# A change to a kernel

A Trainium2 kernel in raw Bass. Each change is traced through the code before it is run; then its result is given, and at the end why.

## The inputs

From the reference program:

~~~python
kernel_name = 'mk_decoder_postln_d4_seqx_r8_3918d8'
~~~

The reference program's inputs, by name, type and shape:

~~~text
x: float32 [8, 128, 256]
ctx_2048: float32 [8, 128, 256]
mask_BxS2_bk0: bool [8, 128]
L0_attn_w_qkv: float32 [3072, 256]
L0_attn_w_proj: float32 [256, 2048]
L0_xattn_Wq: float32 [512, 256]
L0_xattn_Wk: float32 [256, 64]
L0_xattn_Wv: float32 [256, 64]
L0_xattn_Wsk: float32 [256, 64]
L0_xattn_Wsv: float32 [256, 64]
L0_xattn_Wo: float32 [256, 256]
L0_ffn_weight: float32 [256, 256]
L0_ffn_lora_A: float32 [8, 16, 256]
L0_ffn_lora_B: float32 [8, 256, 16]
L0_ffn_router_w: float32 [8, 256]
L1_attn_Wq: float32 [256, 2048]
L1_attn_Wk: float32 [256, 2048]
L1_attn_Wv: float32 [256, 2048]
L1_attn_Wo: float32 [2048, 256]
L1_attn_lambda_init: float32 [16]
L1_xattn_gamma: float32 []
L1_ffn_gate_w: float32 [32, 256]
L1_ffn_Wg: float32 [32, 256, 96]
L1_ffn_Wu: float32 [32, 256, 96]
L1_ffn_Wd: float32 [32, 96, 256]
L1_ffn_cWg: float32 [16, 256, 128]
L1_ffn_cWu: float32 [16, 256, 128]
L1_ffn_cWd: float32 [16, 128, 256]
L2_attn_Wq: float32 [256, 256]
L2_attn_bq: float32 [256]
L2_attn_Wk: float32 [256, 256]
L2_attn_bk: float32 [256]
L2_attn_Wv: float32 [256, 256]
L2_attn_bv: float32 [256]
L2_attn_Wo: float32 [256, 256]
L2_attn_bo: float32 [256]
L2_xattn_w: float32 [256]
L2_xattn_u: float32 [256]
L2_ffn_Wg: float32 [16, 256]
L2_ffn_W1: float32 [16, 176, 256]
L2_ffn_W2: float32 [16, 256, 176]
L2_ffn_W3: float32 [16, 176, 256]
L2_ffn_W1s: float32 [352, 256]
L2_ffn_W2s: float32 [256, 352]
L2_ffn_W3s: float32 [352, 256]
L3_attn_in_proj_w: float32 [256, 1024]
L3_attn_conv_w: float32 [512, 1, 4]
L3_attn_conv_b: float32 [512]
L3_attn_x_proj_w: float32 [512, 160]
L3_attn_dt_proj_w: float32 [128, 512]
L3_attn_dt_proj_b: float32 [512]
L3_attn_out_proj_w: float32 [512, 256]
L3_attn_A_log: float32 [512, 16]
L3_attn_D_param: float32 [512]
L3_ffn_gate_w: float32 [8, 256]
L3_ffn_w1: float32 [8, 128, 256]
L3_ffn_w2: float32 [8, 256, 128]
L3_ffn_w3: float32 [8, 128, 256]
L3_ffn_sw1: float32 [128, 256]
L3_ffn_sw2: float32 [256, 128]
L3_ffn_sw3: float32 [128, 256]
~~~

## The kernel

This version passes the check below. Parts that the changes do not touch are left out, as marked.

~~~python
from collections import namedtuple
from contextlib import ExitStack
import numpy as np
import concourse.bass as bass
from concourse import mybir
F32 = mybir.dt.float32
F32R = mybir.dt.float32r
BF16 = mybir.dt.bfloat16
U16 = mybir.dt.uint16
I32 = mybir.dt.int32
U8 = mybir.dt.uint8
ALU = mybir.AluOpType
# ... lines 13 to 17 left out
SLOTW = 4096
LAYERS = (0, 1, 2, 3, 4, 5, 6, 7, 8, 9, 10, 11)
SM = {}
SMN = 0
for _n, _w in (("r0", 16), ("r1", 64), ("r2", 32), ("r3", 16), ("lam", 16), ("gam", 1), ("bq", 2), ("bqr", 2), ("bk", 2),
               ("bkr", 2), ("bv", 256), ("bo", 256), ("w", 2), ("u", 2), ("cw", 16), ("cb", 4), ("db", 4), ("al", 64),
               ("dp", 4)):
# ... lines 25 to 28 left out
for _n, _w in (("id", 128), ("bm16", 8), ("cos", 128), ("sin", 128), ("lowq", 1), ("lowk", 1)):
# ... lines 30 to 33 left out
for _n, _w in (("idb", 128), ("m0", 512), ("mc", 512)):
    CB[_n] = (CBN, CBN + _w)
    CBN += _w
# ... lines 37 to 43 stand in the diff
RBN = 0
for _n, _w in (("tri", 128), ("ones", 128), ("region", 32)):
# ... lines 46 to 52 stand in the diff
def constants():
    p = np.arange(128)
    cf = np.zeros((128, CFN), np.float32)
# ... lines 56 to 90 left out
            sel[32 * part + np.minimum((128 * i + f) // 176, 16), 56 + i, f] = 1.0
# ... lines 92 to 102 stand in the diff
    return cf, bits(cb), al.reshape(128, 4096), bits(sel.reshape(128, NSEL * 128)), rf, bits(rb)
# ... lines 104 to 109 left out
SEG = ((0, 64), (64, 128), (192, 160), (352, 160))
# ... lines 111 to 123 stand in the diff
    def at(self, n):
        return self.sem, (self.base + n if n > 0 else 0)
class Engine:
    def __init__(self, e, sem):
        self.e, self.sem, self.n, self.seen = e, sem, 0, {}
    def wait_ge(self, sem, value):
        if value > self.seen.get(sem, 0):
            self.seen[sem] = value
            self.e.wait_ge(sem, value)
    def up(self):
        self.n += 1
        return 1
    def settle(self):
        self.wait_ge(self.sem, self.n)
# ... lines 138 to 141 left out
    def tt(self, o, a, b, op):
        return self.e.tensor_tensor(o, a, b, op)
    def ts(self, o, a, s1, op0, s2=None, op1=None):
        if op1 is None:
            return self.e.tensor_scalar(o, a, s1, None, op0)
        return self.e.tensor_scalar(o, a, s1, s2, op0, op1)
    def st3(self, o, a, s, b, op0, op1):
        return self.e.scalar_tensor_tensor(out=o, in0=a, scalar=s, in1=b, op0=op0, op1=op1)
    def red(self, o, i, op, negate=None):
        return self.e.tensor_reduce(o, i, AX, op, negate=negate)
    def scan(self, o, a, b, initial, op0, op1):
        return self.e.tensor_tensor_scan(o, a, b, initial, op0, op1)
def build(nc, A, out):
    with ExitStack() as ctx:
        def sb(name, shape, dt=F32):
# ... lines 157 to 163 stand in the diff
        CT = sb("CT", [128, 2, 1024])
        sm = sb("sm", [128, SMN])
        cf = sb("cf", [128, CFN])
        cb = sb("cb", [128, CBN], BF16)
        CR = sb("CR", [128, NSEL * 128], BF16)
# ... lines 169 to 172 left out
        with nc.sbuf_tensor("WL", [128, 32 * LW], F32) as WL:
            pass
        W = sb("W", [128, 3, SLOTW])
        AR0 = sb("AR0", [128, 11312])
        with nc.sbuf_tensor("AR1", [128, 12288], F32) as AR1:
            pass
        with nc.sbuf_tensor("R1", [128, 12288], F32R) as R1:
            pass
        with nc.sbuf_tensor("R2", [128, 7168], F32R) as R2:
            with nc.sbuf_tensor("AR2", [128, 5120], F32) as AR2:
                pass
        banks = [ctx.enter_context(nc.psum_tensor(f"ps{i}", [128, 512], F32))[:, :] for i in range(8)]
        class Room:
            def __init__(self, *regions):
                self.left = [[t, 0, size] for t, size in regions]
            def take(self, n, dt=F32):
                w = n if dt != BF16 else (n + 1) // 2
                for r in self.left:
                    if r[1] + w <= r[2]:
                        a = r[0][:, r[1]:r[1] + w]
                        r[1] += w
                        return a.bitcast(dt) if dt == BF16 else a
                raise ValueError("no room")
            def ring(self, k, n):
                return [self.take(n) for _ in range(k)]
# ... lines 198 to 214 left out
        s_k = [sem(f"s_k{i}") for i in range(3)]
# ... lines 216 to 224 stand in the diff
        def smc(n):
# ... lines 226 to 234 left out
        def tp(e, o, i):
            n = i.shape[0]
            return e.e.transpose(o, i, ident[0:n, 0:n])
# ... lines 238 to 245 left out
        first_chunk = {}
# ... lines 247 to 250 left out
        released = {}
        def chunk(k):
            return W[:, k % 3, 0:sizes[k]]
        def loaded(k):
            return s_w[k % 3], 16 * (k // 3 + 1)
        Ends = namedtuple("Ends", "added aggr rstd normed xturned xt")
        N = {}
# ... lines 258 to 278 left out
        def dve_add(e, l, b, src, base=None, scalar=None):
# ... lines 280 to 289 left out
        def pool_rstd(e, l, b):
            e.wait_ge(*N[l].aggr.at(b + 1))
            e.ts(rs[:, b:b + 1], mv[:, b, 1:2], 1e-5, ALU.add).then_inc(e.sem, e.up())
            e.settle()
            e.tt(rs[:, b:b + 1], rs[:, b:b + 1], half[:, b:b + 1], ALU.pow).then_inc(N[l].rstd.sem, 1)
# ... lines 295 to 341 left out
        def pe_turn(e, E, T, n=4):
# ... lines 343 to 968 left out
                def copy(j):
                    e.wait_ge(*T.turned.at(j + 1))
                    e.wait_ge(*T.valued.at(j // 2 - 1))
                    e.e.copy(self.P[j % 4], banks[(4, 6)[j % 2]]).then_inc(T.copied.sem, 1)
# ... lines 973 to 1479 left out
            def pe_rank(self, e, b):
                e.wait_ge(*layers[1].T.biased.at(64))
                e.wait_ge(*self.T.weighted.at(b))
                need_xt(e, self.l, b)
                k = banks[2][:, 0:128]
                e.mm(k, XT[:, 0, tok(b)], self.wa[:, 0, :], True, False)
                e.mm(k, XT[:, 1, tok(b)], self.wa[:, 1, :], False, True).then_inc(self.T.ranked.sem, 1)
# ... lines 1487 to 1606 left out
        class ColumnAttention:
# ... lines 1608 to 1650 left out
            def pe(self, e):
                T, l = self.T, self.l
                need_room(e, l)
                for v in range(42):
# ... lines 1655 to 1666 left out
                    if v % 4 == 1 and v >= 13:
                        layers[5].pe_need_bank(e, v // 4 - 3)
# ... lines 1669 to 1678 stand in the diff
            def dve_max(self, e, i):
                T = self.T
                e.wait_ge(*T.scored.at(i // 2 + 1))
                e.wait_ge(*T.exped.at(i - 3))
                e.red(self.m[i % 4][:, 0:2], self.score_bank(i).rearrange("p (h w) -> p h w", h=2), ALU.max,
                      negate=True).then_inc(T.maxed.sem, 1)
            def dve(self, e):
                T, l = self.T, self.l
                need_room(e, l)
                for i in range(2, 83):
# ... lines 1689 to 1691 left out
                    if 0 <= b < 8:
# ... lines 1693 to 1706 stand in the diff
                    s = slice(64 * r, 64 * (r + 1))
                    e.wait_ge(*T.lifted.at(b + 1))
                    e.e.reciprocal(OS[:, s], OS[:, s]).then_inc(e.sem, e.up())
                elif r == 4:
                    e.settle()
                    e.st3(OS[:, 256:512], OS[:, 256:512], smc("gam"), OS[:, 0:256], ALU.mult, ALU.mult).then_inc(T.shared.sem, 1)
# ... lines 1713 to 1750 left out
            def pool_values(self, e, b):
                T = self.T
                e.wait_ge(*T.valued.at(b - 1))
                for h in range(2):
                    to = self.values(b)[:, :, h, :].rearrange("p c (s h d) -> p c s h d", h=2, d=16)[:, :, :, h, :]
# ... lines 1756 to 1769 left out
            def pool(self, e):
                T, l = self.T, self.l
                need_room(e, l)
                e.e.memset(self.VZ[1], 0.0).then_inc(T.zeroed.sem, 1)
                e.wait_ge(*T.zeroed.at(3))
                for b in range(1, 11):
# ... lines 1776 to 1785 stand in the diff
            while f < 128:
                x = (128 * u + f) // width
                n = min(128 - f, width * (x + 1) - 128 * u - f)
                some.append((x, f, n))
                f += n
            return some
        class Experts:
            LAG = 2
            BEGUN = 0
            LATE = 3
            HELD = 4
            FRONTED = 0
            def __init__(self, l, units, free, turn, entries, scaled_in):
# ... lines 1799 to 1818 left out
                first = [sum(n // 768 for n in CHUNKS[l][0:c]) for c in range(len(CHUNKS[l]))]
# ... lines 1820 to 1831 left out
            def weights(self, u):
                c, o = self.where[u]
                return chunk(c)[:, 768 * o:768 * (o + 1)]
# ... lines 1835 to 2074 left out
            def pool(self, e):
                for u in range(3, self.count):
                    self.pool_split(e, u)
                for b in range(4 if self.l < 11 else 8):
                    pool_rstd(e, self.l, b)
        class DispatchedExperts:
            def __init__(self, l):
                self.l = l
# ... lines 2083 to 2122 stand in the diff
            def sp_zero(self, e, regions):
                for x in regions:
# ... lines 2125 to 2136 stand in the diff
                    e.wait_ge(*released[k])
# ... lines 2138 to 2156 stand in the diff
                T = self.T
                e.wait_ge(s_rf, 48 + 32)
                e.wait_ge(*T.chosen.at(b + 1))
                e.mm(self.place(b), self.rbc("tri"), self.mk[:, b], True, False)
                if b == 1:
                    e.mm(self.place(b), self.rbc("ones"), self.mk[:, 0], False, False)
                if b > 1:
# ... lines 2164 to 2177 stand in the diff
                e.wait_ge(*T.xcopied.at(i - 1))
                o = banks[6][:, 256 * (i % 2):256 * (i % 2 + 1)]
                tp(e, o[:, 0:128], self.xg[i % 3][:, 0:128])
                tp(e, o[:, 128:256], self.xg[i % 3][:, 128:256]).then_inc(T.xupright.sem, 1)
# ... lines 2182 to 2199 left out
            def pe_down(self, e, i, at):
                T = self.T
                e.wait_ge(*T.acopied.at(i + 1))
                e.wait_ge(*T.ycopied.at(i))
                o = banks[5][:, 256 * (i % 2):256 * (i % 2 + 1)]
                e.mm(o, self.aL[i % 2][0:96, :], WL[0:96, bass.ds(at[0] + 384, 256)], True, False)
                e.mm(o, self.aS[i % 2], AR1[:, bass.ds(at[1] + 512, 256)], False, True).then_inc(T.down.sem, 1)
            def pe(self, e):
                T = self.T
                self.pe_rank(e, 7)
# ... lines 2210 to 2219 stand in the diff
                    if s + 1 < TILES:
                        at[s + 1] = self.pe_offsets(s + 1)
                    if 1 <= s <= TILES:
                        self.pe_turn_a(e, s - 1)
                    if s + 1 < TILES:
                        self.pe_turn_x(e, s + 1)
                    if s >= 2:
# ... lines 2227 to 2238 stand in the diff
                T = self.T
                if b == 0:
# ... lines 2241 to 2246 stand in the diff
                e.e.max(self.best, self.pad[:, 0:32]).then_inc(e.sem, e.up())
# ... lines 2248 to 2252 left out
                e.ts(self.mk[:, b], self.pad[:, 0:32], BIG, ALU.is_equal).then_inc(T.chosen.sem, 1)
                if b > 0:
                    e.wait_ge(*T.chosen.at(b + 1))
                    e.wait_ge(*T.ranked.at(b))
                    e.wait_ge(*T.counted.at(b - 1))
                    e.tt(self.macc[(b + 1) % 2], self.mk[:, 0] if b == 1 else self.macc[b % 2], self.mk[:, b],
                         ALU.add).then_inc(T.counted.sem, 1)
            def dve_slots(self, e, b):
                T = self.T
# ... lines 2262 to 2294 stand in the diff
                T = self.T
                e.wait_ge(*T.kept.at(8))
# ... lines 2297 to 2314 stand in the diff
                    e.wait_ge(*T.lexped.at(1))
                    e.tt(self.ex, self.ex, self.mk, ALU.mult).then_inc(e.sem, e.up())
                    e.settle()
                    e.red(self.s, self.ex, ALU.add).then_inc(e.sem, e.up())
# ... lines 2319 to 2321 left out
                    e.tt(self.ex, self.ex, self.over(self.s, 32), ALU.mult).then_inc(e.sem, e.up())
                    return
# ... lines 2324 to 2330 stand in the diff
                         ALU.mult).then_inc(e.sem, e.up())
# ... lines 2332 to 2338 left out
            def dve_copy_a(self, e, i):
                T = self.T
                o = banks[4][:, 256 * (i % 2):256 * (i % 2 + 1)]
                e.wait_ge(*T.aturned.at(i + 1))
                e.wait_ge(*T.down.at(i - 1))
                e.e.tensor_copy(self.aL[i % 2][0:96, :], o[0:96, 0:128])
                e.e.tensor_copy(self.aS[i % 2], o[:, 128:256]).then_inc(T.acopied.sem, 1)
            def dve_prod(self, e, i):
                T, g, a, u = self.T, self.sg[i % 2], self.a[i % 2], self.gates(i)[:, 1]
                e.wait_ge(*T.silued.at(i + 1))
# ... lines 2349 to 2359 stand in the diff
                    if j < 3:
                        t.then_inc(e.sem, e.up())
                        e.settle()
                t.then_inc(N[l].added.sem, 1)
                e.wait_ge(*N[l].added.at(b + 1))
                e.e.bn_stats(stt[:, b, :], y).then_inc(e.sem, e.up())
# ... lines 2366 to 2381 stand in the diff
                    self.dve_combine(e, b)
# ... lines 2383 to 2385 left out
            def act_copy_x(self, e, i):
# ... lines 2387 to 2389 left out
                e.e.copy(self.xt[i % 2], banks[6][:, 256 * (i % 2):256 * (i % 2 + 1)]).then_inc(T.xcopied.sem, 1)
            def act_silu(self, e, i):
                T = self.T
                e.wait_ge(*T.gate.at(i + 1))
                e.wait_ge(*T.prod.at(i - 1))
                e.act(self.sg[i % 2], self.gates(i)[:, 0], ACT.Silu).then_inc(T.silued.sem, 1)
# ... lines 2396 to 2404 stand in the diff
                e.e.dma_start(WL[:, 12288:32 * LW], A["gl"][:, 12288:32 * LW]).then_inc(s_late, 16)
                e.wait_ge(*T.lessmax.at(1))
                e.act(self.ex, self.ex, ACT.Exp).then_inc(T.lexped.sem, 1)
# ... lines 2408 to 2416 left out
                    act_copy_state(e, l, b)
# ... lines 2418 to 2447 stand in the diff
            def __init__(self, l):
# ... lines 2449 to 2452 left out
            def rows(u):
# ... lines 2454 to 2476 left out
        class SharedAndTwoExperts(Experts):
# ... lines 2478 to 2484 left out
            def rows(u):
# ... lines 2486 to 2500 left out
            def act_route(self, e, j):
                T = self.T
                if j == 0:
                    e.wait_ge(*T.lessmax.at(1))
                    e.act(self.R.ex, self.R.lg, ACT.Exp, scale=-1.0).then_inc(T.lexped.sem, 1)
            def pool(self, e):
                e.wait_ge(*self.T.shares.at(1))
                self.pool_split(e, 2)
                super().pool(e)
        class RotaryAttention:
# ... lines 2511 to 2518 stand in the diff
                self.v4 = room.take(8 * 16 * 17).rearrange("p (b h e) -> p b h e", b=8, h=16)
                self.KB = room.ring(4, 1024)
                self.E, self.P = room.ring(4, 512), room.ring(3, 512)
                self.m, self.rc = room.ring(4, 4), room.ring(2, 16)
# ... lines 2523 to 2534 stand in the diff
                    for x in range(2):
                        for c2 in range(2):
                            for rot in range(2):
# ... lines 2538 to 2637 left out
            def dve(self, e):
                T, l, five = self.T, self.l, layers[5]
# ... lines 2640 to 2790 left out
            def pool(self, e):
                T, l, five = self.T, self.l, layers[5]
                for n in range(2):
                    for x, dst in ((0, self.q3), (1, self.k3)):
                        for c2 in range(2):
                            t = 8 * n + 4 * x + 2 * c2
# ... lines 2797 to 2804 stand in the diff
# ... lines 2805 to 3624 left out
        layers = [GroupedAttention(0), WindowAttention(1), Lora(2), DifferenceAttention(3), ColumnAttention(4),
                  DispatchedExperts(5), RotaryAttention(6, wkv), wkv, SharedAndFourExperts(8), Mamba(9),
                  MemoryAttention(10), SharedAndTwoExperts(11)]
        at, place = 0, {}
# ... lines 3629 to 3633 left out
        with nc.Block() as block:
            @block.sync
            def _(raw):
                e = Engine(raw, s_own["sp"])
                def weights(k):
                    if k >= 3:
                        e.wait_ge(*released[k - 3])
                    e.e.dma_start(chunk(k), A["wts"][starts[k]:starts[k] + 128 * sizes[k]].rearrange("(p n) -> p n", p=128)).then_inc(s_w[k % 3], 16)
# ... lines 3642 to 3660 left out
                e.e.dma_start(layers[10].m8, A["mask"].partition_broadcast(128)).then_inc(s_m, 16)
                for k in range(6, 9):
# ... lines 3663 to 3673 stand in the diff
                    weights(k)
                layers[8].sp_shares(e, 25)
                for k in range(first_chunk[10], len(sizes)):
# ... lines 3677 to 3683 left out
            def _(raw):
# ... lines 3685 to 3688 left out
            def _(raw):
# ... lines 3690 to 3693 left out
            def _(raw):
# ... lines 3695 to 3698 left out
            def _(raw):
# ... lines 3700 to 3704 left out
def kt(a):
    k, n = a.shape
    return a.reshape(k // 128, 128, n).transpose(1, 0, 2).reshape(128, -1)
def pack(inputs):
    I = {k: np.asarray(v) for k, v in inputs.items()}
    ch = []
# ... lines 3711 to 3714 left out
    if 0 in LAYERS:
        wq, wp = I["L0_attn_w_qkv"], I["L0_attn_w_proj"]
# ... lines 3717 to 3739 left out
    def expert(g, u, d):
        return np.concatenate([g[0:128], u[0:128], g[128:256], u[128:256], pad(d, 256)], 1)
    gl = np.concatenate([expert(I["L1_ffn_Wg"][i], I["L1_ffn_Wu"][i], I["L1_ffn_Wd"][i]) for i in range(32)], 1)
    gs = np.concatenate([expert(I["L1_ffn_cWg"][i], I["L1_ffn_cWu"][i], I["L1_ffn_cWd"][i]) for i in range(16)], 1)
# ... lines 3744 to 3750 stand in the diff
            z[0:2816] = a.reshape(2816, 256)
            z[2816:3168] = s
            return z
# ... lines 3754 to 3768 left out
    def row(a):
# ... lines 3770 to 3782 left out
    small = np.concatenate([np.ascontiguousarray(s[n]) for n in SM], 1)
    cf, cb, al, sel, rf, rb = constants()
# ... lines 3785 to 3788 left out
    xN, xT = both(I["x"])
    if 0 in LAYERS:
# ... lines 3791 to 3798 stand in the diff
    from concourse.bass_utils import run_bass_kernel_spmd as _run
    nc = _bacc.Bacc("TRN2", target_bir_lowering=False, num_devices=1)
    arrays, A = {}, {}
    for name, a in pack(inputs).items():
        arrays[f"in_{name}"] = a
        A[name] = nc.dram_tensor(f"in_{name}", a.shape, mybir.dt.from_np(a.dtype), kind="ExternalInput").ap()
# ... lines 3805 to 3808 left out
~~~

## The check

Each version is built for the chip and then run in the instruction-level simulator with its race detector on. The run must end, and the outputs must be finite and agree with the reference within bounds. A version can fail by a data race, a semaphore race, a deadlock, NaN or inf, wrong values, a read of memory that it has not written, or a refusal by the build. The simulator fills memory that was never written with NaN and refuses most reads of bytes that still belong to an earlier tile.

## Change 1, to the kernel above

~~~diff
--- before.py
+++ after.py
@@ -37,7 +37,7 @@
 NSEL = 24 + 32 + 25
 RF = {}
 RFN = 0
-for _n, _w in (("thr", 8), ("place", 1), ("row", 1), ("large", 32), ("small", 32), ("region", 32)):
+for _n, _w in (("place", 1), ("row", 1), ("own", 1), ("order", 4), ("tag", 8), ("spare", 3), ("large", 32), ("small", 32), ("region", 32)):
     RF[_n] = (RFN, RFN + _w)
     RFN += _w
 RB = {}
@@ -46,7 +46,9 @@
     RB[_n] = (RBN, RBN + _w)
     RBN += _w
 TILES = 63
+LATE = 19
 REGION = 1024
+ROW = 265
 LW, SW = 640, 768
 def bits(a):
     return (np.ascontiguousarray(a, np.float32).view(np.uint32) >> 16).astype(np.uint16)
@@ -92,11 +94,13 @@
     rf = np.zeros((128, RFN), np.float32)
     rb = np.zeros((128, RBN), np.float32)
     ex = np.arange(32)
-    for n, v in (("thr", np.maximum(128.0 * np.arange(8), 0.5) - 1.0 * (np.arange(8) == 0)), ("large", LW * ex),
-                 ("small", SW * (ex // 2)), ("region", REGION * ex)):
+    for n, v in (("order", 128 * TILES + np.arange(4)), ("large", LW * ex), ("small", SW * (ex // 2)),
+                 ("region", REGION * (ex - 32)), ("spare", np.array([0, 0, 32 * REGION]))):
         rf[:, RF[n][0]:RF[n][1]] = v[None, :]
     rf[:, RF["place"][0]] = p
     rf[:, RF["row"][0]] = 128 * p
+    rf[:, RF["own"][0]] = p + 1
+    rf[:, RF["tag"][0]:RF["tag"][1]] = 4 * (128 * np.arange(8)[None, :] + p[:, None])
     rb[:, RB["tri"][0]:RB["tri"][1]] = p[:, None] <= p[None, :]
     rb[:, RB["ones"][0]:RB["ones"][1]] = 1.0
     rb[0, RB["region"][0]:RB["region"][1]] = REGION * ex
@@ -111,13 +115,15 @@
 VPIECES = ((1, 0, 32, 0, 0, 0), (0, 0, 32, 0, 32, 0), (1, 0, 64, 0, 64, 1), (0, 0, 64, 1, 0, 1), (1, 0, 64, 1, 64, 2),
            (1, 64, 32, 2, 0, 2), (0, 32, 32, 2, 32, 2), (0, 64, 32, 2, 64, 2), (1, 32, 32, 2, 96, 3),
            (1, 64, 64, 3, 0, 3), (0, 64, 64, 3, 64, 3))
-CHUNKS = {0: [2560] * 4, 1: [2560], 2: [1040], 3: [4096] * 4, 4: [], 5: [], 6: [3072], 7: [], 8: [3840] * 5,
+CHUNKS = {0: [2560] * 4, 1: [2560], 2: [1040], 3: [4096] * 4, 4: [], 5: [], 6: [], 7: [], 8: [3840] * 5,
           9: [2688, 1536], 10: [], 11: [3840, 3072]}
 ORDER = {8: (4, 0, 1, 2, 3), 11: (1, 0)}
 SHARED = {"read": "kept", "high": "chosen", "rowed": "counted", "scaled": "slots", "lam": "totals", "joined": "tabled",
           "gathered": "places", "oturned": "xupright", "ocopied": "xcopied", "worked": "prod", "gturned": "aturned",
           "gcopied": "acopied", "gwout": "ycopied", "softed": "dproj", "gath_a": "absexp", "gath_d": "onemore",
-          "wproj": "logged", "low": "xproj", "qfirst": "squared"}
+          "wproj": "logged", "low": "xproj", "qfirst": "squared", "vcopied": "fed", "vproj": "duturned",
+          "qplaced": "ducopied", "taken_a": "widened", "taken_d": "startsup", "vplaced": "scanned", "zeroed": "seen",
+          "parity": "spreadC", "shared": "summedup"}
 class Signal:
     def __init__(self, sem, base):
         self.sem, self.base = sem, base
@@ -157,7 +163,8 @@
             return ctx.enter_context(nc.sbuf_tensor(name, shape, dt))
         def sem(name):
             return ctx.enter_context(nc.semaphore(name))
-        X = sb("X", [128, 8, 256])
+        XX = sb("X", [128, 8, ROW])
+        X = XX[:, :, 0:256]
         Y = sb("Y", [128, 8, 256])
         XT = sb("XT", [128, 2, 1024])
         CX = sb("CX", [128, 8, 256])
@@ -216,9 +223,10 @@
         s_b = [sem(f"s_b{i}") for i in range(3)]
         s_sh, s_table = [sem(f"s_sh{i}") for i in range(3)], sem("s_table")
         s_rf, s_zero, s_large, s_late, s_scat = s_c, s_al, s_n, s_y, sem("s_scat")
-        s_xg, s_yg, s_got = s_sh, s_b, [sem(f"s_got{i}") for i in range(4)]
-        xs = nc.dram_tensor("xs", (32 * REGION, 256), F32).ap()
-        ys = nc.dram_tensor("ys", (128 * TILES, 256), F32).ap()
+        s_rot = sem("s_rot")
+        s_xg, s_put, s_z = s_sh, [sem(f"s_put{i}") for i in range(2)], s_b + [sem(f"s_z{i}") for i in range(5)]
+        xs = nc.dram_tensor("xs", (33 * REGION, ROW), F32).ap()
+        zs = nc.dram_tensor("zs", (128 * TILES + 4096, 256), F32).ap()
         sq = nc.dram_tensor("sq", (2, 2, 16, 8, 3, 512), F32).ap()
         shd = nc.dram_tensor("shd", (48, 1024), F32).ap()
         sk = nc.dram_tensor("sk", (2, 2, 8, 8, 3, 512), F32).ap()
@@ -1669,10 +1677,9 @@
                         pe_turn_state(e, l, v // 4 - 3)
                     if v % 4 == 2 and v >= 14:
                         layers[5].pe_logits(e, (v - 14) // 4)
-                    if v % 4 == 2 and v >= 18:
-                        layers[5].pe_rank(e, (v - 18) // 4)
+                    if v % 4 == 0 and v >= 16:
+                        layers[5].pe_rank(e, (v - 16) // 4)
                 layers[5].pe_logits(e, 7)
-                layers[5].pe_rank(e, 6)
             def dve_parity(self, e):
                 e.wait_ge(s_c, 48)
                 e.red(self.par, cfc("bm16").rearrange("p (n h) -> p h n", h=2), ALU.add).then_inc(self.T.parity.sem, 1)
@@ -1693,14 +1700,12 @@
                         self.dve_end(e, b, r)
                     if 0 <= b - 1 < 8 and r == 0:
                         dve_norm(e, l, b - 1)
-                    if r == 4 and b >= 1:
-                        if b >= 2:
-                            layers[5].dve_slots(e, b - 2)
+                    if r == 3 and b >= 1:
                         layers[5].dve_keep(e, b - 1)
-                    if r == 6 and b >= 1:
+                    if r == 5 and b >= 1:
                         layers[5].dve_choose(e, b - 1)
-                layers[5].dve_slots(e, 6)
-                layers[5].dve_keep(e, 7)
+                    if r == 7 and b >= 1:
+                        layers[5].dve_slots(e, b - 1)
             def dve_end(self, e, b, r):
                 T, OS = self.T, self.OS[b % 2]
                 if r < 4:
@@ -1776,10 +1781,10 @@
                     if b < 8:
                         self.pool_keys(e, b)
                         self.pool_values(e, b)
-                    if b >= 5:
-                        layers[5].pool_scatter(e, b - 5)
                     if b >= 3:
                         pool_rstd(e, l, b - 3)
+                    if b >= 4:
+                        layers[5].pool_scatter(e, b - 4)
         shares_sent, tables_sent = [16 * (TILES // 3)] * 3, [0]
         def side_by_side(u, width):
             some, f = [], 0
@@ -2083,40 +2088,40 @@
                 base = 2 * 2304 + 2 * RFN
                 self.rf = CR[:, 2 * 2304:base].bitcast(F32)
                 self.rb = CR[:, base:base + RBN]
-                kept = Room((CR[:, base + RBN:2 * 3584].bitcast(F32), (2 * 3584 - base - RBN) // 2))
                 room = Room((CR[:, base + RBN:2 * 3584].bitcast(F32), (2 * 3584 - base - RBN) // 2),
                             (AR0[:, 10240:11312], 1072))
                 def blocks(n, dt=F32):
                     return room.take(8 * n, dt).rearrange("p (b e) -> p b e", b=8)
-                self.rows2, self.share = blocks(4).bitcast(I32), blocks(4)
-                self.lg, self.mk, self.mS, self.top = blocks(32), blocks(32, BF16), blocks(32), blocks(8)
-                self.rows, self.ex, self.top2 = blocks(4).bitcast(I32), blocks(32), blocks(8)
+                self.share, self.rows = blocks(4), blocks(4).bitcast(I32)
+                self.lg, self.mk, self.mS, self.ex = blocks(32), blocks(32, BF16), blocks(32), blocks(32)
                 self.macc = [room.take(32, BF16) for _ in range(2)]
                 self.pad, self.cut, self.best = room.take(40), room.take(8), room.take(8)
                 self.m, self.s = room.take(8), room.take(8)
-                self.t, self.cum, self.first, self.hit, self.back = (room.take(32) for _ in range(5))
-                self.prod, self.offsets = room.take(96), room.take(3)
-                self.tab = room.take(4).bitcast(I32)
-                self.cmp = self.ex.rearrange("p b e -> p (b e)").rearrange("p (e k) -> p e k", e=32)
-                self.mS2 = self.lg
-                self.equal = CR[:, 512:4608].bitcast(F32)[:, 0:1024].rearrange("p (b j e) -> p b j e", b=8, j=4)
+                self.n, self.t, self.back, self.edge = room.take(32).bitcast(I32), room.take(32), room.take(32), room.take(33)
+                self.below, self.hit, self.start = (room.take(w) for w in (33, 32, 32))
+                self.prod, self.offsets, self.tab = room.take(96), room.take(3), room.take(3).bitcast(I32)
+                self.wide, self.own = room.take(128), room.take(TILES)
+                self.same, self.dest = room.ring(3, 4), [a.bitcast(I32) for a in room.ring(3, 1)]
+                self.to = room.take(1)
+                self.equal = XT[:, 0, :].rearrange("p (b j e) -> p b j e", b=8, j=4)
                 tiles = Room((AR0[:, 8192:10240], 2048))
                 self.sg, self.a, self.aL, self.aS = tiles.ring(2, 224), tiles.ring(2, 224), tiles.ring(2, 128), tiles.ring(2, 128)
                 rings = Room((Y[:, :, :].rearrange("p b n -> p (b n)"), 2048))
-                self.xg, self.xt, self.yg = rings.ring(3, 256), rings.ring(2, 256), rings.ring(3, 256)
-                self.G = [CR[:, 512 + 2048 * i:2560 + 2048 * i].bitcast(F32).rearrange("p (j n) -> p j n", j=4) for i in range(2)]
-                self.G += [AR1[:, 10240 + 1024 * i:11264 + 1024 * i].rearrange("p (j n) -> p j n", j=4) for i in range(2)]
+                self.xg, self.xt, self.yg = rings.ring(3, ROW), rings.ring(2, 256), rings.ring(2, 256)
+                self.G = [W[:, 2 * (b // 4), 1024 * (b % 4):1024 * (b % 4 + 1)] for b in range(8)]
                 n = TILES
                 self.T = stage(logits=8, kept=8, chosen=8, counted=8, ranked=8, slots=8, totals=1, tabled=1, lessmax=1, lexped=1,
-                               places=1, shares=1, xupright=n, xcopied=n, gate=n, silued=n, prod=n, aturned=n, acopied=n,
-                               down=n, ycopied=n)
+                               shares=1, widened=1, startsup=1, owned=1, xupright=n, xcopied=n, gate=n, silued=n, prod=n,
+                               aturned=n, acopied=n, down=n, ycopied=n, directed=n, collected=8)
                 self.router = smc("r1")
             def rfc(self, n):
                 return self.rf[:, RF[n][0]:RF[n][1]]
             def rbc(self, n):
                 return self.rb[:, RB[n][0]:RB[n][1]]
             def place(self, b):
-                return banks[7][:, 256 + 32 * b:288 + 32 * b]
+                return banks[7][:, 256 + 32 * b:288 + 32 * b] if b < 5 else banks[b - 4][:, 0:32]
+            def ids(self, b):
+                return XX[:, b, 256:260]
             def sp_constants(self, e):
                 e.e.dma_start(self.rf, A["rf"]).then_inc(s_rf, 16)
                 e.e.dma_start(self.rb.bitcast(U16), A["rb"]).then_inc(s_rf, 16)
@@ -2125,12 +2130,12 @@
                     e.e.dma_start(xs[REGION * x:REGION * (x + 1), :], A["zero"]).then_inc(s_zero, 16)
             def sp_load(self, e, i):
                 e.wait_ge(*self.T.xupright.at(i - 2))
-                r = nc.values_load(self.tab[i:i + 1, 2:3], engines=[mybir.EngineType.SP], min_val=0, max_val=31 * REGION + 896,
-                                   skip_runtime_bounds_check_because="a tile starts in its expert's region")
-                e.e.dma_start(self.xg[i % 3], xs[bass.ds(r, 128), :]).then_inc(s_xg[i % 3], 16)
-            def sp_store(self, e, i):
-                e.wait_ge(*self.T.ycopied.at(i + 1))
-                e.e.dma_start(ys[128 * i:128 * (i + 1), :], self.yg[i % 3]).then_inc(s_yg[i % 3], 16)
+                e.wait_ge(*self.T.directed.at(i - 2))
+                at = nc.values_load(self.tab[i:i + 1, 2:3], engines=[mybir.EngineType.SP], min_val=0, max_val=32 * REGION,
+                                    skip_runtime_bounds_check_because="a tile's rows lie in its expert's region")
+                if i == 0:
+                    e.wait_ge(s_scat, 16 * 32)
+                e.e.dma_start(self.xg[i % 3], xs[bass.ds(at, 128), :]).then_inc(s_xg[i % 3], 16)
             def sp(self, e):
                 T = self.T
                 for k, o in ((9, 0), (7, 4096), (8, 8192)):
@@ -2138,19 +2143,20 @@
                     e.e.dma_start(WL[:, o:o + 4096], A["gl"][:, o:o + 4096]).then_inc(s_large, 16)
                 e.wait_ge(*N[3].added.at(8))
                 e.e.dma_start(AR1[:, :], A["gs"]).then_inc(s_large, 16)
-                e.wait_ge(s_scat, 16 * 32)
                 e.wait_ge(*T.tabled.at(1))
-                for i in range(3):
+                for i in range(TILES):
                     self.sp_load(e, i)
-                for s in range(-1, TILES + 2):
-                    if s + 4 < TILES:
-                        self.sp_load(e, s + 4)
-                    if s >= 2:
-                        self.sp_store(e, s - 2)
-                e.wait_ge(*T.down.at(TILES))
+                    if i == 8:
+                        layers[6].sp_weights(e)
+                for i in range(2):
+                    e.wait_ge(s_put[i], 16 * ((TILES + 1 - i) // 2))
+                for b in range(8):
+                    e.e.dma_start(self.G[b], zs[128 * TILES + 512 * b:128 * TILES + 512 * (b + 1), :].rearrange("(p j) n -> p (j n)", j=4)).then_inc(s_z[b], 16)
             def pe_logits(self, e, b):
                 e.wait_ge(s_c, 48)
                 need_xt(e, self.l, b)
+                if b >= 5:
+                    e.wait_ge(*layers[4].T.exped.at(64))
                 e.mm(self.place(b), XT[:, 0, tok(b)], self.router[:, 0:32], True, False)
                 e.mm(self.place(b), XT[:, 1, tok(b)], self.router[:, 32:64], False, True).then_inc(self.T.logits.sem, 1)
             def pe_rank(self, e, b):
@@ -2164,14 +2170,21 @@
                     e.wait_ge(*T.counted.at(b - 1))
                     e.mm(self.place(b), self.rbc("ones"), self.macc[b % 2], False, False)
                 e.mm(self.place(b), self.rbc("ones"), self.rbc("region"), False, True).then_inc(T.ranked.sem, 1)
+            def pe_need_bank(self, e, b):
+                e.wait_ge(*self.T.slots.at(min(b, 5)))
             def pe_totals(self, e):
                 T = self.T
                 e.wait_ge(*T.counted.at(7))
                 e.mm(banks[0][:, 0:32], self.rbc("ones"), self.macc[0], True, True).then_inc(T.totals.sem, 1)
+            def pe_starts(self, e):
+                e.wait_ge(*self.T.widened.at(1))
+                tp(e, banks[1][:, 0:TILES], self.wide[0:TILES, :]).then_inc(self.T.startsup.sem, 1)
             def pe_offsets(self, i):
                 why = "offsets are made of an expert's number"
-                return [nc.values_load(self.tab[i:i + 1, x:x + 1], engines=[mybir.EngineType.PE], min_val=0, max_val=most,
-                                       skip_runtime_bounds_check_because=why) for x, most in ((0, 31 * LW), (1, 15 * SW))]
+                _, at = nc.values_load_multi_w_load_instructions(
+                    self.tab[i:i + 1, 0:2], engines=[mybir.EngineType.PE], min_val=0, max_val=31 * LW,
+                    skip_runtime_bounds_check_because=why)
+                return at[0], nc.s_assert_within(at[1], 0, 15 * SW, skip_runtime_bounds_check_because=why)
             def pe_turn_x(self, e, i):
                 T = self.T
                 e.wait_ge(s_xg[i % 3], 16 * (i // 3 + 1))
@@ -2210,10 +2223,11 @@
                 self.pe_totals(e)
                 e.wait_ge(s_large, 16 + 64)
                 e.wait_ge(*T.tabled.at(1))
+                self.pe_starts(e)
                 at = {0: self.pe_offsets(0)}
                 self.pe_turn_x(e, 0)
                 for s in range(TILES + 2):
-                    if s == 19:
+                    if s == LATE:
                         e.wait_ge(s_late, 32 + 16)
                     if s < TILES:
                         self.pe_gate(e, s, at[s])
@@ -2227,12 +2241,8 @@
                         self.pe_down(e, s - 2, at.pop(s - 2))
                 for b in range(4):
                     pe_turn_state(e, self.l, b)
-            def pe_need_bank(self, e, b):
-                e.wait_ge(*self.T.kept.at(b))
-                e.wait_ge(*self.T.slots.at(b - 1))
             def dve_keep(self, e, b):
                 T = self.T
-                e.wait_ge(*T.ranked.at(b))
                 e.wait_ge(*T.logits.at(b + 1))
                 e.e.tensor_copy(self.lg[:, b], self.place(b)).then_inc(T.kept.sem, 1)
             def dve_choose(self, e, b):
@@ -2241,6 +2251,7 @@
                     e.wait_ge(s_rf, 48 + 32)
                     e.e.memset(self.pad[:, 32:40], -BIG).then_inc(e.sem, e.up())
                     e.e.memset(self.cut, -BIG).then_inc(e.sem, e.up())
+                    e.e.tensor_copy(XX[:, :, 264:265], self.rfc("tag").unsqueeze(2)).then_inc(e.sem, e.up())
                 e.wait_ge(*T.kept.at(b + 1))
                 e.ts(self.pad[:, 0:32], self.lg[:, b], CLAMP, ALU.min).then_inc(e.sem, e.up())
                 e.settle()
@@ -2262,33 +2273,38 @@
                 e.wait_ge(*T.ranked.at(b + 1))
                 e.tt(self.mS[:, b], self.place(b), self.mk[:, b], ALU.mult).then_inc(e.sem, e.up())
                 e.settle()
-                e.e.max(self.top[:, b], self.mS[:, b]).then_inc(e.sem, e.up())
-                e.settle()
-                e.ts(self.rows[:, b], self.top[:, b, 0:4], -1.0, ALU.add).then_inc(T.slots.sem, 1)
+                e.e.max(XX[:, b, 256:264], self.mS[:, b]).then_inc(e.sem, e.up())
+                e.settle()
+                e.ts(self.rows[:, b], self.ids(b), -1.0, ALU.add).then_inc(T.slots.sem, 1)
             def dve_table(self, e):
                 T = self.T
+                e.e.memset(self.edge[:, 0:1], 0.0).then_inc(e.sem, e.up())
                 e.wait_ge(*T.totals.at(1))
-                e.tt(self.cmp, banks[0][:, 0:32].unsqueeze(2).broadcast_to([128, 32, 8]),
-                     self.rfc("thr").unsqueeze(1).broadcast_to([128, 32, 8]), ALU.is_gt).then_inc(e.sem, e.up())
-                e.settle()
-                e.red(self.t, self.cmp, ALU.add).then_inc(e.sem, e.up())
-                e.settle()
-                e.scan(self.cum, self.t, self.t, 0.0, ALU.add, ALU.max).then_inc(e.sem, e.up())
-                e.settle()
-                e.tt(self.first, self.cum, self.t, ALU.subtract).then_inc(e.sem, e.up())
-                e.settle()
-                e.ts(self.hit, self.first, self.rfc("place"), ALU.is_le).then_inc(e.sem, e.up())
-                e.st3(self.back, self.first, -128.0, self.rfc("region"), ALU.mult, ALU.add).then_inc(e.sem, e.up())
-                e.settle()
-                e.st3(self.hit, self.cum, self.rfc("place"), self.hit, ALU.is_gt, ALU.mult).then_inc(e.sem, e.up())
-                e.settle()
-                e.tt(self.prod[:, 0:32], self.hit, self.rfc("large"), ALU.mult).then_inc(e.sem, e.up())
-                e.tt(self.prod[:, 32:64], self.hit, self.rfc("small"), ALU.mult).then_inc(e.sem, e.up())
-                e.st3(self.prod[:, 64:96], self.back, self.rfc("row"), self.hit, ALU.add, ALU.mult).then_inc(e.sem, e.up())
-                e.settle()
-                e.red(self.offsets, self.prod.rearrange("p (x e) -> p x e", x=3), ALU.add).then_inc(e.sem, e.up())
-                e.settle()
-                e.e.tensor_copy(self.tab[:, 0:3], self.offsets).then_inc(T.tabled.sem, 1)
+                e.ts(self.n, banks[0][:, 0:32], 127.0, ALU.add).then_inc(e.sem, e.up())
+                e.settle()
+                e.ts(self.n, self.n, 7, ALU.logical_shift_right).then_inc(e.sem, e.up())
+                e.settle()
+                e.ts(self.t, self.n, 1.0, ALU.max).then_inc(e.sem, e.up())
+                e.settle()
+                e.scan(self.edge[:, 1:33], self.t, self.t, 0.0, ALU.add, ALU.max).then_inc(e.sem, e.up())
+                e.settle()
+                e.ts(self.below, self.edge, self.rfc("place"), ALU.is_le).then_inc(e.sem, e.up())
+                e.st3(self.back, self.edge[:, 0:32], -128.0, self.rfc("region"), ALU.mult, ALU.add).then_inc(e.sem, e.up())
+                e.settle()
+                e.tt(self.hit, self.below[:, 0:32], self.below[:, 1:33], ALU.subtract).then_inc(e.sem, e.up())
+                e.settle()
+                p = self.prod.rearrange("p (x e) -> p x e", x=3)
+                e.tt(p[:, 0], self.hit, self.rfc("large"), ALU.mult).then_inc(e.sem, e.up())
+                e.tt(p[:, 1], self.hit, self.rfc("small"), ALU.mult).then_inc(e.sem, e.up())
+                e.st3(p[:, 2], self.back, self.rfc("row"), self.hit, ALU.add, ALU.mult).then_inc(e.sem, e.up())
+                e.settle()
+                e.red(self.offsets, p, ALU.add).then_inc(e.sem, e.up())
+                e.settle()
+                e.tt(self.tab, self.offsets, self.rfc("spare"), ALU.add).then_inc(T.tabled.sem, 1)
+                e.ts(self.wide, self.offsets[:, 2:3].broadcast_to([128, 128]), 32.0 * REGION, ALU.add).then_inc(T.widened.sem, 1)
+            def dve_own(self, e):
+                e.wait_ge(*self.T.startsup.at(1))
+                e.ts(self.own, banks[1][:, 0:TILES], self.rfc("own"), ALU.add).then_inc(self.T.owned.sem, 1)
             def over(self, v, n):
                 return v.unsqueeze(2).broadcast_to([128, 8, n])
             def dve_less(self, e):
@@ -2297,18 +2313,6 @@
                 e.red(self.m, self.lg, ALU.max).then_inc(e.sem, e.up())
                 e.settle()
                 e.tt(self.ex, self.lg, self.over(self.m, 32), ALU.subtract).then_inc(T.lessmax.sem, 1)
-            def dve_places(self, e):
-                T = self.T
-                e.wait_ge(*T.lessmax.at(1))
-                e.tt(self.mS2, self.mS, self.back.unsqueeze(1).broadcast_to([128, 8, 32]), ALU.subtract).then_inc(e.sem, e.up())
-                e.settle()
-                e.tt(self.mS2, self.mS2, self.mk, ALU.mult).then_inc(e.sem, e.up())
-                e.settle()
-                for b in range(8):
-                    t = e.e.max(self.top2[:, b], self.mS2[:, b])
-                t.then_inc(e.sem, e.up())
-                e.settle()
-                e.ts(self.rows2, self.top2[:, :, 0:4], -1.0, ALU.add).then_inc(T.places.sem, 1)
             def dve_shares(self, e, part):
                 T = self.T
                 if part == 0:
@@ -2324,7 +2328,7 @@
                 h = slice(4 * (part - 1) % 8, 4 * (part - 1) % 8 + 4)
                 if part < 3:
                     e.tt(self.equal[:, h], self.mS[:, h].unsqueeze(2).broadcast_to([128, 4, 4, 32]),
-                         self.top[:, h, 0:4].unsqueeze(3).broadcast_to([128, 4, 4, 32]), ALU.is_equal).then_inc(e.sem, e.up())
+                         XX[:, h, 256:260].unsqueeze(3).broadcast_to([128, 4, 4, 32]), ALU.is_equal).then_inc(e.sem, e.up())
                 elif part < 5:
                     e.settle()
                     e.tt(self.equal[:, h], self.equal[:, h], self.ex[:, h].unsqueeze(2).broadcast_to([128, 4, 4, 32]),
@@ -2349,11 +2353,26 @@
                 e.wait_ge(*T.aturned.at(i - 1))
                 e.tt(a[:, 0:96], g[:, 0:96], u[:, 0:96], ALU.mult)
                 e.st3(a[:, 96:224], g[:, 96:224], 0.05, u[:, 96:224], ALU.mult, ALU.mult).then_inc(T.prod.sem, 1)
+            def dve_same(self, e, i):
+                e.wait_ge(*self.T.owned.at(1))
+                e.wait_ge(s_xg[i % 3], 16 * (i // 3 + 1))
+                e.ts(self.same[i % 3], self.xg[i % 3][:, 256:260], self.own[:, i:i + 1], ALU.is_equal).then_inc(e.sem, e.up())
+            def dve_direct(self, e, i):
+                e.settle()
+                e.st3(self.same[i % 3], self.rfc("order"), self.xg[i % 3][:, 264:265], self.same[i % 3], ALU.add,
+                      ALU.mult).then_inc(e.sem, e.up())
+            def dve_dest(self, e, i):
+                T = self.T
+                e.settle()
+                if i >= 3:
+                    e.wait_ge(s_put[(i - 3) % 2], 16 * ((i - 3) // 2 + 1))
+                e.red(self.to, self.same[i % 3], ALU.max).then_inc(e.sem, e.up())
+                e.settle()
+                e.ts(self.dest[i % 3], self.rfc("place"), 128.0 * i, ALU.add, self.to, ALU.max).then_inc(T.directed.sem, 1)
             def dve_combine(self, e, b):
-                T, l, y, G = self.T, self.l, Y[:, b, :], self.G[b % 4]
-                e.wait_ge(*T.places.at(1))
+                T, l, y, G = self.T, self.l, Y[:, b, :], self.G[b].rearrange("p (j n) -> p j n", j=4)
                 e.wait_ge(*T.shares.at(1))
-                e.wait_ge(s_got[b % 4], 64 * (b // 4 + 1))
+                e.wait_ge(s_z[b], 16)
                 need_x(e, l, b)
                 for j in range(4):
                     t = e.st3(y, G[:, j, :], self.share[:, b, j:j + 1], y if j else X[:, b, :], ALU.mult, ALU.add)
@@ -2366,16 +2385,21 @@
                 e.settle()
                 e.e.bn_aggr(mv[:, b, :], stt[:, b, :]).then_inc(N[l].aggr.sem, 1)
             def dve(self, e):
+                self.dve_keep(e, 7)
                 self.dve_choose(e, 7)
                 self.dve_slots(e, 7)
                 self.dve_table(e)
                 self.dve_less(e)
-                self.dve_places(e)
+                self.dve_own(e)
                 for s in range(TILES + 1):
+                    if s < TILES:
+                        self.dve_same(e, s)
                     if s >= 1:
                         self.dve_copy_a(e, s - 1)
                     if s < TILES:
+                        self.dve_direct(e, s)
                         self.dve_prod(e, s)
+                        self.dve_dest(e, s)
                     if 4 <= s < 11:
                         self.dve_shares(e, s - 4)
                 for b in range(4):
@@ -2396,9 +2420,9 @@
             def act_copy_y(self, e, i):
                 T = self.T
                 e.wait_ge(*T.down.at(i + 1))
-                if i >= 3:
-                    e.wait_ge(s_yg[i % 3], 96 + 16 * (i // 3))
-                e.e.copy(self.yg[i % 3], banks[5][:, 256 * (i % 2):256 * (i % 2 + 1)]).then_inc(T.ycopied.sem, 1)
+                if i >= 2:
+                    e.wait_ge(s_put[i % 2], 16 * (i // 2))
+                e.e.copy(self.yg[i % 2], banks[5][:, 256 * (i % 2):256 * (i % 2 + 1)]).then_inc(T.ycopied.sem, 1)
             def act(self, e):
                 T, l = self.T, self.l
                 e.wait_ge(*N[l - 1].added.at(8))
@@ -2418,30 +2442,24 @@
             def pool_scatter(self, e, b):
                 T = self.T
                 if b == 0:
-                    e.wait_ge(s_zero, 16 + 16 * 32)
+                    e.wait_ge(s_zero, 16 + 16 * 33)
                 need_x(e, self.l, b)
                 e.wait_ge(*T.slots.at(b + 1))
                 for j in range(4):
                     e.e.indirect_dma_start(xs[:, :], bass.IndirectOffsetOnAxis(ap=self.rows[:, b, j:j + 1], axis=0),
-                                           X[:, b, :], None).then_inc(s_scat, 16)
-            def pool_gather(self, e, b):
-                T = self.T
-                if b == 0:
-                    e.wait_ge(*T.places.at(1))
-                    for i in range(3):
-                        e.wait_ge(s_yg[i], 96 + 16 * (TILES // 3))
-                    e.wait_ge(*T.shares.at(1))
-                e.wait_ge(*N[self.l].added.at(b - 3))
-                for j in range(4):
-                    e.e.indirect_dma_start(self.G[b % 4][:, j, :], None, ys[:, :],
-                                           bass.IndirectOffsetOnAxis(ap=self.rows2[:, b, j:j + 1], axis=0)).then_inc(s_got[b % 4], 16)
+                                           XX[:, b, :], None).then_inc(s_scat, 16)
+            def pool_put(self, e, i):
+                T = self.T
+                e.wait_ge(*T.directed.at(i + 1))
+                e.wait_ge(*T.ycopied.at(i + 1))
+                e.e.indirect_dma_start(zs[:, :], bass.IndirectOffsetOnAxis(ap=self.dest[i % 3], axis=0), self.yg[i % 2],
+                                       None).then_inc(s_put[i % 2], 16)
             def pool(self, e):
-                self.pool_scatter(e, 6)
                 self.pool_scatter(e, 7)
-                for b in range(6):
-                    self.pool_gather(e, b)
-                    if 1 <= b < 5:
-                        pool_rstd(e, self.l, b - 1)
+                for i in range(TILES):
+                    self.pool_put(e, i)
+                for b in range(4):
+                    pool_rstd(e, self.l, b)
         class SharedAndFourExperts(Experts):
             BEGUN = 1
             FRONTED = 1
@@ -2511,8 +2529,9 @@
             def __init__(self, l, after):
                 self.l, self.after = l, after
                 room, early = after.room, after.early
-                w = chunk(first_chunk[l])
-                self.ws = [w[:, 512 * i:512 * (i + 1)].rearrange("p (c n) -> p c n", c=2) for i in range(6)]
+                self.wq = [CR[:, 512 + 1024 * i:1536 + 1024 * i].bitcast(F32) for i in range(4)]
+                self.wq += [CR[:, 7168 + 1024 * i:8192 + 1024 * i].bitcast(F32) for i in range(2)]
+                self.ws = [w.rearrange("p (c n) -> p c n", c=2) for w in self.wq]
                 self.tmp = early.ring(4, 512)
                 self.q3 = early.take(2048).rearrange("p (c n) -> p c n", c=2)
                 self.k3 = room.take(2048).rearrange("p (c n) -> p c n", c=2)
@@ -2523,12 +2542,15 @@
                 self.ox, self.oT = room.ring(2, 256), room.ring(2, 256)
                 self.T = stage(ones=1, made=24, taken=24, roped=8, keyed=16, scored=32, maxed=32, exped=32, turned=32,
                                copied=32, valued=32, divided=8, upright=8, lifted=8, biased=8, wout=8)
-                released[first_chunk[l]] = self.T.wout.at(8)
+            def sp_weights(self, e):
+                e.wait_ge(*N[self.l - 2].added.at(8))
+                for i, w in enumerate(self.wq):
+                    e.e.dma_start(w, A["wrot"][:, 512 * i:512 * (i + 1)]).then_inc(s_rot, 16)
             def made(self, n, x, c2, rot):
                 return 12 * n + 4 * x + 2 * c2 + rot
             def pe(self, e):
                 T, l = self.T, self.l
-                e.wait_ge(*loaded(first_chunk[l]))
+                e.wait_ge(s_rot, 16 * 6)
                 for n in range(2):
                     for b in range(4 * n, 4 * n + 4):
                         need_xt(e, l, b)
@@ -2797,8 +2819,6 @@
                             if t in (0, 2):
                                 for b in (4 + t, 5 + t):
                                     pool_rstd(e, 5, b)
-                                    if t == 0:
-                                        five.pool_gather(e, b + 2)
                             if t == 4:
                                 e.wait_ge(*five.T.down.at(TILES))
                                 e.e.memset(self.v4[:, :, :, 16:17], 1.0).then_inc(T.ones.sem, 1)
@@ -3663,11 +3683,12 @@
                     weights(k)
                 layers[5].sp_zero(e, range(16))
                 weights(9)
-                layers[5].sp_zero(e, range(16, 32))
+                layers[5].sp_zero(e, range(16, 33))
                 layers[5].sp(e)
-                for k in range(10, 13):
+                weights(10)
+                e.wait_ge(*N[5].added.at(8))
+                for k in range(11, 13):
                     weights(k)
-                e.wait_ge(*N[5].added.at(8))
                 e.e.dma_start(CR[:, 5120:7168].bitcast(U16), A["sel"][:, 5120:7168]).then_inc(s_sel, 16)
                 for k in range(13, first_chunk[10]):
                     released_by_shares(k - 3)
@@ -3744,7 +3765,7 @@
     rot = np.arange(256).reshape(16, 2, 8)[:, ::-1].reshape(256)
     if 6 in LAYERS:
         q, k, v, o = (I["L2_attn_W" + n] for n in "qkvo")
-        ch.append(np.concatenate([kt(q.T), kt(q[rot].T), kt(k.T), kt(k[rot].T), kt(v.T), kt(o.T)], 1))
+        wrot = np.concatenate([kt(q.T), kt(q[rot].T), kt(k.T), kt(k[rot].T), kt(v.T), kt(o.T)], 1)
     if 8 in LAYERS:
         def up(a, s):
             z = np.zeros((3200, 256), np.float32)
@@ -3791,8 +3812,8 @@
         xT = np.ascontiguousarray(xT.reshape(128, 2, 8, 8, 4, 4).transpose(0, 1, 3, 4, 2, 5)).reshape(128, 2, 1024)
     cN, cT = both(I["ctx_2048"])
     return {"wts": wts, "small": small, "cf": cf, "cb": cb, "alibi": al.reshape(128, 8, 512), "sel": sel, "xN": xN,
-            "xT": xT, "cN": cN, "cT": cT, "rf": rf, "rb": rb, "gl": gl, "gs": gs,
-            "zero": np.zeros((REGION, 256), np.float32),
+            "xT": xT, "cN": cN, "cT": cT, "rf": rf, "rb": rb, "gl": gl, "gs": gs, "wrot": wrot,
+            "zero": np.zeros((REGION, ROW), np.float32),
             "mask": np.ascontiguousarray(I["mask_BxS2_bk0"]).reshape(1024)}
 def kernel(**inputs):
     import concourse.bacc as _bacc
~~~

### Trace

1. The hunks in order.
   - Constants: the RF columns change, and `LATE` and `ROW = 265` are added.
   - `CHUNKS[6]` becomes empty, and `SHARED` gains names.
   - `X` becomes a view of `XX`, `[128, 8, 265]`.
   - Semaphores: `s_yg` and `s_got` go. `s_rot` and `s_put` come, and `s_z = s_b + [5 new]`. DRAM `ys` becomes `zs`, and `xs` gets 33 regions and 265 columns.
   - Layer 4: rank, keep, choose, slots and scatter are issued earlier.
   - Layer 5: new rooms, `G` in `W` slots 0 and 2, `place(b)` for b >= 5 in banks 1 to 3, and new `pe_starts`, `dve_own`, `dve_same`, `dve_direct`, `dve_dest` and `pool_put`. The gathers go.
   - Layer 6: weights go to `CR` under `s_rot`.
   - SP: one more zero region, and chunks 11 and 12 wait for `added`.
   - Packing: `wrot` and the wider `zero`.

2. Row contents. `e.e.max(XX[:, b, 256:264], self.mS[:, b])` writes columns 256 to 263, the tag copy in `dve_choose(0)` writes column 264, and the norm writes 0 to 255. Is every one of the 265 columns written before the scatter? `pool_scatter` has `need_x(e, self.l, b)` and `slots.at(b + 1)`. The slots increment follows `settle` calls on the same engine that count the tag copy. This closes.

3. Zero count. Regions: `range(16)` plus `range(16, 33)` is 33 DMAs. The wait is `16 + 16 * 33`. It agrees.

4. Rank schedule. `pe_rank(b)` runs at v = 16+4b, so b = 0 is at 16 and b = 6 at 40. `pe_logits(b)` runs at 14+4b, with b = 7 after the loop. The old trailing `dve_keep(7)` moves into layer 5, consistent with the DVE loop stopping before r = 3 of b = 8. Does dropping `ranked.at(b)` in `dve_keep` expose bank 7? Rank b-1 is issued at v = 12+4b, before logits b, and the Trainium skill's TensorE page says matmuls complete in program order. `logits.at(b + 1)` therefore covers it. Rank b waits for `chosen`, after the keep.

5. Bank 7 against the state turn at v = 17+4b for block b+1. `pe_need_bank` waits for `slots.at(min(b, 5))`. For block 1 that is slots 0, which needs rank 0 at v = 16, already issued. For block 5 it is `slots.at(5)`, the last routing read of bank 7. Blocks 5 to 7 use banks 1, 2 and 3, and `exped.at(64)` guards the scores. Other users of those banks in layer 4 are in left-out lines.

6. Table. `below[e] = edge[e] <= place`, and `hit = below[0:32] - below[1:33]` gives one expert per tile. With `t = max(n, 1)` and `edge[0] = 0`, a used tile p starts at `region + 128 * (p - edge)`. A tile past the end has offset 0, plus `spare` 32*1024, which is the zero region. `own` adds p+1, the one-based slot. Ids equal slot plus one, so they match their own row.

7. Destination. A match gives `128*63 + j + 4*token`, at most 8064 + 4095, inside `128 * TILES + 4096`. A row with no match gives `128*i + p`, below 8064. Values are in bounds.

8. Put ring. Even tiles: 32 puts. Odd: 31. SP waits for `16 * ((63 + 1 - i) // 2)`, which is 512 and 496; both match. `act_copy_y(2)` waits for `s_put[0] >= 16`, the put of tile 0. `dve_dest(3)` waits for `s_put[0] >= 16`, also tile 0, before rewriting `dest[0]`. Middle trip i = 30: the copy waits for 16*15 on `s_put[0]`, that is tiles 0 to 28. This closes.

9. Load ring. `sp_load(3)` waits for `xupright.at(1)` and `directed.at(1)`, so both readers of `xg[0]` have finished. `s_scat` is awaited at i = 0 with 512, for 32 scatters: seven blocks in layer 4's Pool loop (b = 4 to 10) plus block 7. It agrees.

10. Bank 1 in `pe_starts` and `dve_own`. PE can go on to gates 0 and 1 before `dve_own` reads `banks[1]`. Do the gates lie in bank 1? The lines of `gates` and `pe_gate` are left out, so this stays undecided.

11. Return loads. SP issues `e.e.dma_start(self.G[b], zs[...]).then_inc(s_z[b], 16)` and DVE waits for `e.wait_ge(s_z[b], 16)` in `dve_combine`. What do these semaphores hold beforehand? `s_z` for b = 0, 1, 2 is `s_b[0]`, `s_b[1]`, `s_b[2]`. The passing code used the same three as `s_yg`, with `e.wait_ge(s_yg[i % 3], 96 + 16 * (i // 3))`. For i = 3 that is 112 after the single store 0 on that semaphore. Reusing `yg[0]` needs exactly that store, so the prior count is 96. Its final wait was `96 + 16 * (TILES // 3)`, the same base.

12. Does the diff take those earlier 96 counts away? No hunk touches another use of `s_b`. The names `s_yg` and `s_b` meet only at the alias line, and the old layer-5 stores were counted above 96. So before the new DMAs `s_b[0..2]` stand at 96, and they would reach 112 when the block has landed. The wait of 16 is met at once. For b = 3 to 7 the semaphores are new and 16 is right.

13. Is `G[0]` ordered otherwise? `G[0]` is `W[:, 0, 0:1024]`. The DMA follows both `s_put` waits, that is after the last put. DVE reaches `dve_combine(0)` after `dve_copy_a(62)`. Its other waits are `shares.at(1)` and `need_x`, neither linked to the DMA. Tile 62 must still pass `pe_down`, `act_copy_y` and `pool_put` before SP issues the DMA. DVE therefore reads `W` slot 0 before or during the write, holding old weights of chunk 9. Nothing orders the two in either direction. The same holds for `G[1]` and `G[2]`.

14. Remaining places. Chunk 10 is now layer 8's first and goes to slot 1, away from `G`. Chunks 11 and 12 go to slots 2 and 0 and wait for `N[5].added.at(8)`, after the combines. `s_rot` gets 6 increments and the wait is 96. `collected` is never incremented, and no printed line waits for it. The new `SHARED` pairs depend on left-out lines.

15. Weighing. The wait in `dve_combine` for blocks 0 to 2 is below the 96 already counted, so it orders nothing on any schedule. DVE reads `W` while the load from `zs` is unordered with it. Wrong values would follow as well, but the race detector meets the unordered pair first. Bank 1 in step 10 is only possible. The forecast is a data race on `G[0]`.

Verdict before the run: it fails with a data race (chance of passing: 7 in 100).

### Result

The version read memory that it had not written, or went out of bounds.

~~~text
RuntimeError: Attempt to read data for sbuf tensor W (id: 20) accessed memory that's potentially conflicting with
  - WL (line 180, 
~~~

## Trying a fix

Steps 11 to 13 found it: `s_z[0..2]` already stand at 96, so `dve_combine` reads `G[0]` in `W` before the load. The cut message names `W` and `WL`: those bytes still hold expert weights, not chunk 9. Blocks 0 to 2 need 112.

~~~diff
--- before.py
+++ after.py
@@ -2373,5 +2373,5 @@
                 T, l, y, G = self.T, self.l, Y[:, b, :], self.G[b].rearrange("p (j n) -> p j n", j=4)
                 e.wait_ge(*T.shares.at(1))
-                e.wait_ge(s_z[b], 16)
+                e.wait_ge(s_z[b], 112 if b < 3 else 16)
                 need_x(e, l, b)
                 for j in range(4):
~~~

The reused semaphores reach 112 only when their block of `zs` has landed, and the five new ones reach 16, so each combine reads `W` after the bytes pass from `WL` to `W`. The old waits that started at 96 support this base. The risk lies behind the fault: layer 6 now puts weights in `CR` columns 7168 to 9215, where constants for layer 8 likely stood, and the new `SHARED` pairs rest on left-out lines. A pass is somewhat more likely than not. Chance of passing: 62 in 100.

The patched version passed the check.

The run confirms that the three raised waits were enough for this check; it was not run on a chip. The patch cures the order and gives up no part of the change; the five new semaphores keep their wait of 16. The increments that bring `s_b[0..2]` to 96 stand in left-out lines, so the base of 96 rests on the old `s_yg` waits, which passed, and not on a count of those increments. The forecast guessed at left-out lines when it put layer 8's constants in `CR` columns 7168 to 9215. The pass shows no fault there and does not say what those columns held.

## Why change 1 failed

The rule that decides the class is the checker's: most reads of bytes still owned by another tensor are refused, and so was this one. Before the change these lines were safe because the `s_yg` waits carried the 96, and the gathers counted on the fresh `s_got`. The cut message names no instruction, so b = 0 is only the likely reader. By the code a chip would be harmed too, since DVE could combine expert weights instead of outputs; that was not run.

The trace in hindsight. Steps 11 and 12 hold and decide the failure. The class was lost in step 13, "holding old weights of chunk 9", and in step 15, "the race detector meets the unordered pair first".

The first is false. The printed `sp` loads `A["gl"]` into `WL[:, o:o + 4096]` for `(9, 0), (7, 4096), (8, 8192)`. `WL` is closed before `W` is allocated, so the two share addresses, and the last writer of columns 0 to 1023 was a DMA under the name `WL`.

The second was assumed without asking which check fires first. The DMA into `G[0]` needs tile 62 to pass `pe_down`, `act_copy_y` and `pool_put`, while DVE needs none of these, so the read likely stands before that write in time. At such a read the stated refusal of bytes that belong to an earlier tile applies. Asking under which name those bytes were last written would have shown it.

Step 10's question about bank 1 stayed open. The patched version leaves those lines alone and passes, so no fault was shown there.

To carry over. When a new semaphore list reuses old semaphores, add the count that each of them already carries to every new wait on it. If a wait proves too low, ask which tensor name owns the bytes at the early read, since an aliased buffer can make it a stale-owner read before any race is reported.
